# A change to a kernel

A Trainium2 kernel in raw Bass. Each change is traced through the code before it is run; then its result is given, and at the end why.

## The inputs

From the reference program:

~~~python
kernel_name = 'mk_conv_attn_hybrid_d2_conv_nhwc256_r2_672dbb'
~~~

The reference program's inputs, by name, type and shape:

~~~text
x: float32 [4, 32, 32, 128]
L0_conv_v_w: float32 [128, 256]
L0_conv_v_b: float32 [256]
L0_conv_qd_w: float32 [128, 144]
L0_conv_qd_b: float32 [144]
L0_conv_qs_w: float32 [128, 72]
L0_conv_qw_w: float32 [128, 72]
L0_conv_qw_b: float32 [72]
L0_conv_out_w: float32 [256, 128]
L0_conv_out_b: float32 [128]
L0_conv_prior: float32 [1, 1, 1, 1, 9, 2]
L0_conv_dscale: float32 [1, 1, 1, 8, 1, 1]
L1_attn_W_x: float32 [256, 128]
L1_attn_b_x: float32 [256]
L1_attn_W_slice: float32 [32, 32]
L1_attn_b_slice: float32 [32]
L1_attn_W_temp: float32 [1, 32]
L1_attn_b_temp: float32 [1]
L1_attn_W_out: float32 [128, 256]
L1_attn_b_out: float32 [128]
L1_ffn_Wr: float32 [128, 8]
L1_ffn_br: float32 [8]
L1_ffn_ln_g: float32 [8, 128]
L1_ffn_ln_b: float32 [8, 128]
L1_ffn_W1: float32 [8, 128, 512]
L1_ffn_b1: float32 [8, 512]
L1_ffn_W2: float32 [8, 512, 128]
L1_ffn_b2: float32 [8, 128]
~~~

## The kernel

This version passes the check below. Parts that the changes do not touch are left out, as marked.

~~~python
from contextlib import ExitStack
from collections import namedtuple
import concourse.bass as bass
from concourse import mybir
F32 = mybir.dt.float32
I32 = mybir.dt.int32
U32 = mybir.dt.uint32
ALU = mybir.AluOpType
ACT = mybir.ActivationFunctionType
AX = mybir.AxisListType.X
P = 128
B, HH, WW, C = 4, 32, 32, 128
N = HH * WW
NT = N // P
TILES = B * NT
G, GC, K = 8, 32, 9
NI, NU, NV = 2, 2, 3
# ... lines 18 to 32 left out
IMAGES_GROUPS = B * G
# ... lines 34 to 39 left out
HG, S, DH = 4, 32, 32
# ... lines 41 to 45 left out
TOP = 2
ROWS = TOP * NT + E - 1
TURNS = (ROWS + 3) // 4
CHUNKS = (0, 8, 16, ROWS)
RING = 4
GROUP_SLOTS = PARTS * len(CHUNK_SETS)
SLOTS = G * GROUP_SLOTS
LAST = IMAGES_GROUPS * GROUP_SLOTS
# ... lines 54 to 66 left out
PE_STEPS = {9: ("turn_tn",), 11: ("temps",), 16: ("logits0",), 17: ("logits1",), 18: ("logits2",), 19: ("logits3",),
            21: ("turn_e0",), 23: ("turn_e1",), 25: ("sums",), 26: ("eid",), 27: ("M",), 28: ("out",),
            35: ("turn_xt",), 36: ("router",),
# ... lines 70 to 76 stand in the diff
             32: ("normalise1",), 34: ("stats2",), 36: ("top",), 38: ("normalise2",), 40: ("gates",), 43: ("rows",),
             44: ("columns0",), 45: ("b2",), 46: ("columns1",), 47: ("columns2",)}
# ... lines 79 to 84 left out
PICK_SLOT, PICK_SLOTS = 89, 12
# ... lines 86 to 104 left out
x_away x_within x_ready y_away y_within y_ready a_summed a_taken a_lifted out_summed out_copied
# ... lines 106 to 111 left out
xn_ready xt_turned xt_copied router_summed router_chain exp_ready gate_chain gate_done gate_turned
gateT_copied b2_summed b2_added
sort_consts rows_zeroed own_chain ranks_summed rank_chain slots_ready tiles_ready columns_ready rows_sorted
# ... lines 115 to 120 stand in the diff
    return slot % 2 == 1 and (n < SLOTS or 8 < slot < 56)
LIFTED = [0]
for _n in range(LAST):
# ... lines 124 to 131 left out
def tile_of(b, slot):
    return [i for i in range(ROWS + 1) if tile_slots(b)[i] == slot]
def pick_slot(b):
    return LATE_PICK_SLOT if b == LATE else PICK_SLOT
# ... lines 136 to 143 left out
def share_of(slot, first, slots, count):
    at = slot - first
    return range(count * at // slots, count * (at + 1) // slots) if 0 <= at < slots else range(0)
def conv_attn_moe(nc, t_in, out):
    x_d = t_in["x"].rearrange("b h w c -> (b h w) c").rearrange("(b t p) c -> b p t c", t=NT, p=P)
    out_d = out.rearrange("b h w c -> (b h w) c").rearrange("(b t p) c -> b p t c", t=NT, p=P)
    with ExitStack() as ctx:
        def sb(name, shape, dt=F32):
            return ctx.enter_context(nc.sbuf_tensor(name, shape, dt))
        def sem(name):
            return ctx.enter_context(nc.semaphore(name))
# ... lines 155 to 163 stand in the diff
        head_mask = sb("head_mask", [P, P])
        head_pick = sb("head_pick", [P, P])
        wq = sb("wq", [C, COLS])
        wv = sb("wv", [C, G * GC])
# ... lines 168 to 171 left out
        outw = sb("outw", [P, G, C])
        outb_b = sb("outb_b", [P, C])
        boutb_b = sb("boutb_b", [P, C])
# ... lines 175 to 187 left out
        lnbT = sb("lnbT", [C, E])
        b1_turned = sb("b1_turned", [P, EJ])
        ring = sb("ring", [P, RING, 2, HID])
        b2 = sb("b2", [P, C])
        picked = sb("picked", [P, TOP * NT, C])
# ... lines 193 to 195 left out
        row_i = sb("row_i", [P, 2], I32)
        row_f = sb("row_f", [P, 1])
        pick = sb("pick", [P, NV])
# ... lines 199 to 205 stand in the diff
        full_tiles = sb("full_tiles", [P, E])
        x_tok = sb("x_tok", [P, TILES, C])
# ... lines 208 to 215 left out
        at = [0]
# ... lines 217 to 248 left out
        at[0] = 0
        tn_tok = part(NT * C).rearrange("p (t c) -> p t c", t=NT)
# ... lines 251 to 256 left out
        x_flat = xsb[:, :, :, :, :].rearrange("p d s v x -> p (d s v x)")
        y_flat = ysb[:, :, :, :, :].rearrange("p d s u y -> p (d s u y)")
# ... lines 259 to 262 left out
        at[0] = 0
        gateT = part(N)[:, 0:4 * P].rearrange("p (h n) -> p h n", n=P)
        xn_tok = part(NT * C).rearrange("p (t c) -> p t c", t=NT)
        xtT = part(N)
        row_base = part(NT * E).rearrange("p (t e) -> p t e", e=E)
        row_marks = part(TOP * NT * E).rearrange("p (c t e) -> p c t e", c=TOP, e=E)
# ... lines 269 to 271 left out
        assert at[0] <= REGION - ROWS * C - ROWS * P - 2 * HID
        at[0] = REGION - ROWS * C - ROWS * P - 2 * HID
        xsT = part(ROWS * P).rearrange("p (i n) -> p i n", i=ROWS)
# ... lines 275 to 282 stand in the diff
            vd[:, 0, :, :].rearrange("p x c -> p (x c)"), vd[:, 1, :, :].rearrange("p x c -> p (x c)"),
# ... lines 284 to 290 stand in the diff
            return xsT[:, i, :] if b < B - 1 else last_xsT[:, i, :]
        gn_stats = sb("gn_stats", [P, 2, 6])
# ... lines 293 to 302 left out
        norms = sb("norms", [P, NT, 4])
# ... lines 304 to 359 left out
        tiles_loaded = (s.tiles_loaded_0, s.tiles_loaded_1, s.tiles_loaded_2)
# ... lines 361 to 391 left out
        def _(sp):
            def load(dst, src, which="rest"):
                loads[which] += 1
                sp.dma_start(dst, src).then_inc(s.weights_loaded if which == "rest" else s.conv_weights_loaded, 16)
            def bc(ap, n, rows=P):
                return ap.rearrange("(o n) -> o n", o=1).broadcast_to([rows, n])
            def load_conv_weights():
# ... lines 399 to 412 left out
                sp.wait_ge(s.constants_made, EARLY_CLEAR)
                load(vbias[0:1, :], bc(t_in["L0_conv_v_b"], G * GC, 1), "conv")
            def load_other_weights():
# ... lines 416 to 423 left out
                load(boutb_b[:, :], bc(t_in["L1_attn_b_out"], C))
                load(bx_b[:, :], bc(t_in["L1_attn_b_x"], 256))
                with nc.allow_non_contiguous_dma(reason="bias columns of a few hundred numbers"):
# ... lines 427 to 431 left out
                load(wr[:, :], t_in["L1_ffn_Wr"])
# ... lines 433 to 442 stand in the diff
                for g in range(G):
                    sp.dma_start(values_dram[b][g].rearrange("(t p) c -> p t c", p=P),
                                 v_sb[:, :, g * GC:(g + 1) * GC]).then_inc(s.values_stored, 16)
            def store_rows(b):
                sp.wait_ge(s.rows_copied, TURN_STEPS * (b + 1))
                sp.dma_start(rows_dram[b], rowstage.rearrange("p g r n -> p (g r n)")).then_inc(s.rows_stored, 16)
            def load_rows_of(ig):
                b, g = ig // G, ig % G
                if ig == 2 or g == 0:
                    sp.wait_ge(s.rows_stored, 16 * (b + 1))
                if ig >= 4:
                    sp.wait_ge(s.x_away, len(CHUNK_SETS) * (ig - 1))
                    sp.wait_ge(s.y_ready, NU * len(CHUNK_SETS) * (ig - 1))
# ... lines 456 to 458 left out
            def load_values(ig):
                b, g = ig // G, ig % G
                if g == 0:
                    sp.wait_ge(s.values_stored, 16 * G * (b + 1))
                if ig >= 2:
                    sp.wait_ge(s.out_summed, ig - 1)
                for j in range(4):
                    sp.dma_start(vd[j * GRID:(j + 1) * GRID, ig % 2, :, :].rearrange("p x c -> p (x c)"),
                                 values_dram[b][g].rearrange("(y x) c -> y (x c)", x=GRID))\
                      .then_inc(values_loaded[ig % 2], 16)
# ... lines 469 to 474 stand in the diff
                    sp.wait_ge(s.tiles_ready, b + 1)
                if i >= RING:
                    sp.wait_ge(s.expert_summed, ROWS * b + i - RING + 1)
                elif b:
                    sp.wait_ge(s.expert_summed, ROWS * b)
                e = sp.value_load(owner_no[0:1, b % 2, i:i + 1], min_val=0, max_val=E - 1)
                sp.dma_start(ring_part(b, i, 0), t_in["L1_ffn_W1"][bass.ds(e, 1), :, :].rearrange("e d h -> d (e h)"))\
                  .then_inc(ring_loaded[r], 16)
                sp.dma_start(ring_part(b, i, 1).rearrange("p (j d) -> p j d", j=HJ),
                             t_in["L1_ffn_W2"][bass.ds(e, 1), :, :].rearrange("e (j p) d -> p (e j) d", p=P))\
                  .then_inc(ring_loaded[r], 16)
            def load_experts():
                sp.wait_ge(s.out_summed, IMAGES_GROUPS)
                for e in range(E):
                    sp.dma_start(resident[:, e, 0, :], t_in["L1_ffn_W1"][e]).then_inc(s.experts_resident, 16)
                    sp.dma_start(resident[:, e, 1, :].rearrange("p (j d) -> p j d", j=HJ),
                                 t_in["L1_ffn_W2"][e].rearrange("(j p) d -> p j d", p=P))\
                      .then_inc(s.experts_resident, 16)
            def load_rows(b):
# ... lines 494 to 502 stand in the diff
                if b:
                    sp.wait_ge(s.rows_picked, 16 * TOP * NT * b)
                sp.dma_start(expert_dram.rearrange("(i p) c -> p i c", p=P)[:, CHUNKS[q]:CHUNKS[q + 1], :],
                             row_chunk(b, q)).then_inc(s.expert_stored, 16)
            def work(b, slot):
# ... lines 508 to 511 left out
                    load_rows(b)
                for i in tile_of(b, slot):
# ... lines 514 to 521 stand in the diff
                if b == 0:
                    for image_no, step in prep_steps(SP_PREP, slot):
# ... lines 524 to 527 left out
                for b_, at in (works(b, slot) if b < B else tail_works(slot)):
                    work(b_, at)
            sp.dma_start(image(0), x_d[0]).then_inc(s.x_first_loaded, 16)
            load_conv_weights()
            for b in range(1, B):
                sp.dma_start(image(b), x_d[b]).then_inc(s.x_rest_loaded, 16)
# ... lines 534 to 548 left out
            sp.wait_ge(s.image_stored, 16 * B)
        @block.gpsimd
        def _(pl):
# ... lines 552 to 554 left out
            pl.affine_select(out=ident[:, :], in_=ident[:, :], compare_op=ALU.not_equal, fill=1.0, base=0,
                             pattern=[[-1, P]], channel_multiplier=1).then_inc(s.constants_made, 1)
            def block_diagonal(m, size, done):
                v = m[:, :].rearrange("p (a c) -> p a c", c=size)
                pl.affine_select(out=v, in_=v, compare_op=ALU.is_ge, fill=0.0, base=0,
                                 pattern=[[-size, P // size], [0, size]], channel_multiplier=1)\
                  .then_inc(s.constants_made, 1)
                pl.wait_ge(s.constants_made, done + 1)
                pl.affine_select(out=v, in_=v, compare_op=ALU.is_ge, fill=0.0, base=size - 1,
                                 pattern=[[size, P // size], [0, size]], channel_multiplier=-1)\
                  .then_inc(s.constants_made, 1)
            block_diagonal(gn_avg, GN_GROUP, 3)
            for d in range(2):
                pl.iota(pos_i[:, d, :].rearrange("p (w v k) -> p w v k", w=NI * NU, v=NV),
                        pattern=[[256, NI * NU], [1, NV], [0, K]], base=0, channel_multiplier=NV)\
                  .then_inc(s.constants_made, 1)
            pl.iota(row_i[:, :], pattern=[[0, 2]], base=0, channel_multiplier=1).then_inc(s.constants_made, 1)
            pl.iota(grid_i, pattern=[[1, GRID]], base=0, channel_multiplier=0).then_inc(s.constants_made, 1)
# ... lines 573 to 575 left out
            for u in range(NU):
                other = slice((1 - u) * NV * K, (2 - u) * NV * K)
                pl.memset(turn_in[:, :, 2 + u, :, other], 0.0).then_inc(s.constants_made, 1)
            pl.memset(xwide[:, N:N + 8], 0.0).then_inc(s.constants_made, 1)
# ... lines 580 to 583 left out
            for q in range(4):
                if q:
                    pl.wait_ge(s.constants_made, 18 + q)
# ... lines 587 to 600 stand in the diff
                c, t = m // NT, m % NT
                if m == 0:
                    pl.wait_ge(s.slots_ready, b + 1)
                    pl.wait_ge(s.xn_ready, b + 1)
                    pl.wait_ge(s.rows_zeroed, 16)
# ... lines 606 to 614 stand in the diff
                    if b:
                        pl.wait_ge(s.rows_added, TOP * NT * b)
                pl.indirect_dma_start(picked[:, m, :], None, expert_dram,
                                      bass.IndirectOffsetOnAxis(ap=row_no[:, b % 2, m:m + 1], axis=0))\
                  .then_inc(s.rows_picked, 16)
            def side(b, slot):
# ... lines 621 to 628 stand in the diff
                    wait_rows(pl, ig)
                if ch >= DEPTH:
                    pl.wait_ge(s.a_summed, PARTS * (ch - DEPTH + 1))
                pl.tensor_tensor(ysb[:, ch % DEPTH, 0:sets, NU - 1, :],
                                 rows_of(ig)[:, 1, first:first + sets].rearrange("p (s o) -> p s o", o=1)
                                 .broadcast_to([P, sets, GRID]),
                                 count[:, :].rearrange("p (o q) -> p o q", o=1).broadcast_to([P, sets, GRID]),
                                 ALU.subtract).then_inc(s.y_away, 1)
            def weigh(ch):
                ig, first, sets = chunk_of(ch)
                pl.wait_ge(s.y_within, ch + 1)
                for u in range(NU):
                    pl.tensor_tensor(ysb[:, ch % DEPTH, 0:sets, u, :], ysb[:, ch % DEPTH, 0:sets, NU - 1, :],
                                     rows_of(ig)[:, 2 + u, first:first + sets].rearrange("p (s o) -> p s o", o=1)
                                     .broadcast_to([P, sets, GRID]), ALU.mult).then_inc(s.y_ready, 1)
# ... lines 644 to 649 left out
            for n in range(LAST):
                ch, part_no = n // PARTS, n % PARTS
                if part_no == 0:
                    if ch + 3 < ALL_CHUNKS:
                        y_distances(ch + 3)
# ... lines 655 to 660 stand in the diff
        def _(pe):
            later_steps = [later for slot in range(SLOTS) for later in prep_steps(PE_PREP, slot)]
            def prepare(b, step):
                if b:
                    at = later_steps.index((b, step))
# ... lines 666 to 746 left out
            def products(n):
# ... lines 748 to 761 left out
                last.then_inc(s.a_summed, 1)
# ... lines 763 to 822 left out
            def wait_for_banks(b, slot):
# ... lines 824 to 836 left out
                for image_no, at in works(b, slot):
# ... lines 838 to 841 left out
                    for i in last_of([(tile_slots(image_no)[i], i) for i in range(ROWS + 1)], at):
                        pe.wait_ge(s.hidden_ready, ROWS * image_no + min(i + 1, ROWS))
                        pe.wait_ge(s.expert_copied, ROWS * image_no + i)
            def attend(b, step):
                woven = b < B - 1
                if step == "turn_tn":
# ... lines 848 to 850 left out
                    if b and woven:
                        pe.wait_ge(s.hidden_ready, ROWS * b)
                        pe.wait_ge(s.expert_copied, ROWS * b)
# ... lines 854 to 915 left out
                elif step == "turn_xt":
                    pe.wait_ge(s.en_chain, 4 * b + 3)
                    pe.wait_ge(s.attn_added, b + 1)
                    for t in range(NT):
                        last = pe.transpose(pcol(bank_of(b, 15), t), tn_tok[:, t, :], ident[:, :])
                    last.then_inc(s.xt_turned, 1)
                elif step == "router":
# ... lines 923 to 925 left out
                                         start=True, stop=True)
# ... lines 927 to 933 stand in the diff
                    pe.matmul(ps[:, bank, 0:NT * E], earlier[:, :], marks[:, 1:NT + 1, :].rearrange("p t e -> p (t e)"),
# ... lines 935 to 950 left out
            def turn_rows(b, q):
                pe.wait_ge(tiles_loaded[q // 2], 16 * (b + 1))
                pe.wait_ge(s.b2_added, b + 1)
                if q == 0 and b == B - 1:
                    pe.wait_ge(s.hidden_ready, ROWS * b)
                    pe.wait_ge(s.expert_copied, ROWS * b)
# ... lines 957 to 977 left out
            def finish(b, i):
                pe.wait_ge(s.hidden_ready, ROWS * b + i + 1)
                if b < B - 1:
                    if i:
                        pe.wait_ge(s.expert_copied, ROWS * b + i)
                elif i >= 2:
                    pe.wait_ge(s.expert_copied, ROWS * b + i - 1)
# ... lines 985 to 1052 left out
        def _(act):
            act.wait_ge(s.small_constants, 1)
            def prepare(b, step):
                if step == 0:
                    act.wait_ge(s.x_transposed, b + 1)
                    act.activation(xnorm, two(6), ACT.Copy).then_inc(s.x_copied, 1)
# ... lines 1059 to 1077 left out
                else:
# ... lines 1079 to 1085 left out
                    act.activation(rowstage[:, 2 * h:2 * h + 2, :, :].rearrange("p g r n -> p g (r n)"),
                                   ps[:, bank:bank + 2, 0:KINDS * SETS], ACT.Copy).then_inc(s.rows_copied, 1)
            def turn_weights():
                act.wait_ge(s.weights_turned, 1)
                act.activation(wxT[:, :], ps[:, 6, 0:256], ACT.Copy).then_inc(s.turned_copied, 1)
# ... lines 1091 to 1093 left out
                act.activation(lnbT[:, :], ps[:, 7, P + E:P + 2 * E], ACT.Copy).then_inc(s.ln_cols_copied, 1)
                act.activation(lngT[:, :], ps[:, 7, P:P + E], ACT.Copy).then_inc(s.ln_cols_copied, 1)
                act.activation(ws_bd, ps[:, 7, 0:P], ACT.Copy).then_inc(s.ln_cols_copied, 1)
                act.activation(b1_turned[:, :], ps[:, 7, 2 * P:2 * P + EJ], ACT.Copy).then_inc(s.ln_cols_copied, 1)
            def join_weights():
                act.wait_ge(s.weights_joined, 1)
                act.activation(wc[:, :], ps[:, 6, 0:2 * P], ACT.Copy).then_inc(s.joined_copied, 1)
                act.activation(wtc[:, :], ps[:, 6, 2 * P:2 * P + 2 * DH], ACT.Copy).then_inc(s.joined_copied, 1)
# ... lines 1102 to 1110 left out
            def spread_out(ig):
# ... lines 1112 to 1114 left out
                for m in range(4):
                    j, u = m // 2, m % 2
                    act.activation(osp[:, ig % 2, :, u, :].rearrange("p i (q r) -> p i q r", r=NA)
                                   [:, :, :, NV * j:NV * j + NV],
                                   ps[:, m, 0:NI * AM].rearrange("p (i q v) -> p i q v", i=NI, v=NV),
                                   ACT.Copy).then_inc(s.out_copied, 1)
            def lift(n):
                bank = PRODUCT_BANK[n % GROUP_SLOTS]
                first, m = first_column(n)
                act.wait_ge(s.a_summed, n + 1)
                act.activation(asb[:, :, :, first:first + m].rearrange("p x i m -> p i x m"),
                               ps[:, bank:bank + 2, 0:GRID * m].rearrange("p i (m x) -> p i x m", x=GRID),
                               ACT.Copy).then_inc(s.a_lifted, 1)
            def attend(b, step):
# ... lines 1129 to 1131 left out
                elif step == "tnT":
                    act.wait_ge(s.tn_turned, b + 1)
                    act.activation(tnT, two(bank_of(b, 0)), ACT.Copy).then_inc(s.tnT_copied, 1)
# ... lines 1135 to 1144 left out
                elif step in ("e0", "e1"):
                    h = int(step[-1])
                    act.wait_ge(s.e_turned, 2 * b + h + 1)
                    act.activation(own(b).e_tok[:, :, h * P:(h + 1) * P],
                                   two(bank_of(b, 10 + h)).rearrange("p (t c) -> p t c", t=NT),
                                   ACT.Copy).then_inc(s.e_copied, 1)
                elif step == "sums":
                    act.wait_ge(s.slice_sums, b + 1)
                    act.activation(own(b).sums, ps[:, bank_of(b, 12), 0:2 * P].rearrange("p (h n) -> p h n", h=2),
                                   ACT.Copy).then_inc(s.sums_copied, 1)
                elif step == "M":
                    act.wait_ge(s.M_summed, b + 1)
                    act.wait_ge(s.scale_done, b + 1)
                    for h in range(2):
                        act.activation(own(b).Msb[:, h, :], ps[:, bank_of(b, 13), h * P:(h + 1) * P], ACT.Copy,
                                       scale=a_sc[:, h:h + 1]).then_inc(s.M_copied, 1)
                elif step == "std1":
                    act.wait_ge(s.en_stats1, b + 1)
                    act.activation(f_sd[:, :], norms[:, :, 1], ACT.Sqrt, bias=eps_col[:, :]).then_inc(s.en_std1, 1)
                elif step == "std2":
                    act.wait_ge(s.en_stats2, b + 1)
                    act.activation(f_sd[:, :], norms[:, :, 3], ACT.Sqrt, bias=eps_col[:, :]).then_inc(s.en_std2, 1)
                elif step == "xt":
                    act.wait_ge(s.xt_turned, b + 1)
                    act.activation(xtT, two(bank_of(b, 15)), ACT.Copy).then_inc(s.xt_copied, 1)
# ... lines 1170 to 1175 stand in the diff
                    act.activation(gateT, ps[:, bank, 0:4 * P].rearrange("p (h n) -> p h n", n=P), ACT.Copy)\
                       .then_inc(s.gateT_copied, 1)
# ... lines 1178 to 1233 left out
        def _(dve):
            def chain(sem, ins, value):
                ins.then_inc(sem, 1)
                dve.wait_ge(sem, value)
# ... lines 1238 to 1283 left out
            def prepare(b, step):
# ... lines 1285 to 1293 left out
                elif step == 2:
# ... lines 1295 to 1299 left out
                    dve.scalar_tensor_tensor(gn_spread[:, :], gn_diff[:, :], gn_diff[:, :], gn_mv[:, 1:2],
                                             ALU.mult, ALU.add).then_inc(s.spread, 1)
# ... lines 1302 to 1316 left out
                elif step == 16:
                    dve.tensor_tensor(image(b), image(b), outb_b[:, :].rearrange("p (o c) -> p o c", o=1)
                                      .broadcast_to([P, NT, C]), ALU.add).then_inc(s.out_bias_added, 1)
# ... lines 1320 to 1380 left out
            def turn_weights():
# ... lines 1382 to 1384 left out
                dve.tensor_scalar(wt_bd, head_mask[:, :], wt_col[:, :], None, ALU.mult).then_inc(s.setup_done, 1)
            def join_weights():
                dve.wait_ge(s.weights_joined, 1)
                dve.tensor_scalar(bslice_col[:, :], ps[:, 7, 0:2], bslice_raw[:, :], -LOG_NEG_LOG_EPS, ALU.add, ALU.add)
                dve.tensor_tensor(btemp_col[:, :], btemp_col[:, :], ps[:, 7, 2:3], ALU.add).then_inc(s.biases_joined, 1)
            def x_distances(ch, grid):
# ... lines 1391 to 1393 left out
                if ch >= DEPTH:
                    dve.wait_ge(s.a_summed, PARTS * (ch - DEPTH + 1))
# ... lines 1396 to 1400 left out
            def y_ramp(ch, units=None):
# ... lines 1402 to 1406 left out
                else:
                    dve.scalar_tensor_tensor(v, v, 0.0, units.rearrange("p (o q) -> p o q", o=1)
                                             .broadcast_to([P, sets, GRID]), ALU.max, ALU.min).then_inc(s.y_within, 1)
            def take(n):
                bank = PRODUCT_BANK[n % GROUP_SLOTS]
                first, m = first_column(n)
                dve.wait_ge(s.a_summed, n + 1)
# ... lines 1414 to 1425 left out
            def attend(b, step):
# ... lines 1427 to 1447 left out
                elif step == "bout":
                    dve.wait_ge(s.tile_normalised, b + 1)
                    dve.tensor_tensor(img, img, boutb_b[:, :].rearrange("p (o c) -> p o c", o=1)
                                      .broadcast_to([P, NT, C]), ALU.add).then_inc(s.bout_added, 1)
# ... lines 1452 to 1460 left out
                elif step[:-1] == "logits":
# ... lines 1462 to 1465 left out
                    dve.tensor_tensor(half, half, ps[:, bank_of(b, 6 + i) + 1, :], ALU.mult).then_inc(s.logits_done, 1)
# ... lines 1467 to 1477 left out
                elif step == "norms":
# ... lines 1479 to 1484 left out
                    dve.tensor_tensor(a_sc[:, :], a_sc[:, :], a_rs[:, :], ALU.mult).then_inc(s.scale_done, 1)
                elif step == "bdE":
                    dve.wait_ge(s.eid_summed, b + 1)
                    dve.tensor_tensor(own(b).bdE, ps[:, bank_of(b, 12) + 1, 0:256].rearrange("p (h n) -> p h n", h=2),
                                      head_mask[:, :].rearrange("p (o n) -> p o n", o=1).broadcast_to([P, 2, P]),
                                      ALU.mult).then_inc(s.bdE_done, 1)
# ... lines 1491 to 1512 left out
                elif step == "stats2":
                    dve.wait_ge(s.en_chain, 4 * b + 3)
                    own_wait(dve)
                    for t in range(NT):
                        last = dve.bn_stats(f_stats[:, t, :], tn_tok[:, t, :])
                    chain(s.en_chain, last, 4 * b + 4)
                    own_wait(dve)
                    for t in range(NT):
                        last = dve.bn_aggr(norms[:, t, 2:4], f_stats[:, t, :])
                    last.then_inc(s.en_stats2, 1)
                elif step == "normalise2":
# ... lines 1524 to 1530 stand in the diff
                    find_top(b)
# ... lines 1532 to 1537 left out
                elif step == "b2":
                    dve.wait_ge(s.b2_summed, b + 1)
                    dve.tensor_tensor(img, img, two(bank_of(b, 19)).rearrange("p (t c) -> p t c", t=NT), ALU.add)\
# ... lines 1541 to 1558 left out
            def find_gates(b):
                dve.wait_ge(s.exp_ready, b + 1)
                chain(s.gate_chain, dve.tensor_scalar(g_den[:, :], g_e[:, :], 1.0, None, ALU.add), 8 * b + 1)
                if b >= 2:
                    dve.wait_ge(s.rows_added, TOP * NT * (b - 1))
# ... lines 1564 to 1569 left out
                chain(s.gate_chain, dve.tensor_tensor(marks[:, 1:NT + 1, :], chosen[:, 0, :, :], chosen[:, 1, :, :],
                                                      ALU.add), 8 * b + 5)
                chain(s.gate_chain, dve.tensor_tensor(by_two[:, 2:NT + 2, :], marks[:, 1:NT + 1, :], marks[:, 0:NT, :],
                                                      ALU.add), 8 * b + 6)
                chain(s.gate_chain, dve.tensor_tensor(by_four[:, 4:NT + 4, :], by_two[:, 2:NT + 2, :], by_two[:, 0:NT, :],
                                                      ALU.add), 8 * b + 7)
                dve.tensor_tensor(by_two[:, 2:NT + 2, :], by_four[:, 4:NT + 4, :], by_four[:, 0:NT, :], ALU.add)
                dve.tensor_tensor(gate[:, :, :], chosen[:, 0, :, :], along(g_w[:, b % 2, 0, :], E), ALU.mult)
                chain(s.gate_chain, dve.tensor_tensor(gate2[:, :, :], chosen[:, 1, :, :], along(g_w[:, b % 2, 1, :], E),
                                                      ALU.mult), 8 * b + 8)
                dve.tensor_tensor(gate[:, :, :], gate[:, :, :], gate2[:, :, :], ALU.add).then_inc(s.gate_done, 1)
            def find_rows(b):
# ... lines 1582 to 1588 stand in the diff
                chain(s.rank_chain, dve.tensor_tensor(tile_marks, before_e[:, :, :],
                                                      across(tile_count[:, :], E), ALU.mult), RC * b + 3)
                chain(s.rank_chain, dve.tensor_reduce(first_tile[:, :], tile_marks, AX, ALU.add), RC * b + 4)
                chain(s.rank_chain, dve.scalar_tensor_tensor(row_base, across(first_tile[:, :], NT), float(P),
                                                             sums[:, 0:NT, :], ALU.mult, ALU.add), RC * b + 5)
                chain(s.rank_chain, dve.tensor_tensor(
                    row_marks, chosen[:, :, :, :],
                    row_base.rearrange("p (o t) e -> p o t e", o=1).broadcast_to([P, TOP, NT, E]),
                    ALU.mult), RC * b + 6)
                chain(s.rank_chain, dve.tensor_reduce(row_f32[:, :], row_marks
                                                      .rearrange("p c t e -> p (c t) e"), AX, ALU.add), RC * b + 7)
                if b >= 2:
                    dve.wait_ge(s.rows_picked, 16 * TOP * NT * (b - 1))
# ... lines 1602 to 1605 left out
                dve.tensor_scalar(owner_no[:, b % 2, :], owner_f[:, :], -1.0, None, ALU.add).then_inc(s.tiles_ready, 1)
            def find_columns(b, step):
# ... lines 1608 to 1619 left out
                elif step == 1:
                    for j in range(HJ):
                        last = dve.tensor_tensor(owner_col[:, :, j, :], owner,
                                                 across(b1_turned[:, :].rearrange("p (e j) -> p e j", j=HJ)[:, :, j],
                                                        ROWS), ALU.mult)
                    chain(s.own_chain, last, CC * b + 5)
                else:
                    dve.tensor_reduce(b1_col[:, b % 2, :, :].rearrange("p i j -> p (i j)"), owner_col
                                      .rearrange("p i j e -> p (i j) e"), AX, ALU.add).then_inc(s.columns_ready, 1)
            def scale_rows(b, q):
                if q == 0:
                    dve.wait_ge(s.columns_ready, b + 1)
                dve.wait_ge(s.tiles_turned, TURNS * b + q + 1)
                for i in range(4 * q, min(4 * q + 4, ROWS)):
                    last = dve.tensor_scalar(turned_rows(b, i), ps[:, 6 + q % 2, i % 4 * P:(i % 4 + 1) * P],
                                             scale_col[:, b % 2, i:i + 1], shift_col[:, b % 2, i:i + 1], ALU.mult, ALU.add)
                last.then_inc(s.tiles_scaled, 1)
            def copy_rows(b, i):
                dve.wait_ge(s.expert_summed, ROWS * b + i + 1)
                dve.tensor_copy(rows_of_tile(b, i), ps[:, expert_bank(b, i), 0:C]).then_inc(s.expert_copied, 1)
            def copy_weights(i):
                if i == 0:
# ... lines 1642 to 1645 left out
                e = dve.value_load(owner_no[0:1, (B - 1) % 2, i:i + 1], min_val=0, max_val=E - 1)
                dve.tensor_copy(tail_ring[i % RING], resident[:, bass.ds(e, 1), :, :].rearrange("p e w n -> p (e w) n"))\
# ... lines 1648 to 1655 stand in the diff
                x1 = x_tok[:, b * NT + t, :]
                dve.scalar_tensor_tensor(x1, picked[:, m, :], g_w[:, b % 2, c, t:t + 1], x1, ALU.mult, ALU.add)\
                   .then_inc(s.rows_added, 1)
            def work(b, slot):
# ... lines 1660 to 1662 left out
                    scale_rows(b, q)
                if b == B - 1 and slot == TAIL_WEIGHT_SLOT:
                    for i in range(RING):
                        copy_weights(i)
                for i in tile_of(b, slot):
                    if i:
                        copy_rows(b, i - 1)
                        if b == B - 1 and i - 1 + RING < ROWS:
                            copy_weights(i - 1 + RING)
                for m in share_of(slot, add_slot(b), ADD_SLOTS, TOP * NT):
# ... lines 1673 to 1694 left out
            for n in range(LAST):
# ... lines 1696 to 1701 left out
                if n % PARTS == 0 and ch + 2 < ALL_CHUNKS:
                    dve.wait_ge(s.a_summed, n + 1)
# ... lines 1704 to 1729 left out
~~~

## The check

Each version is built for the chip and then run in the instruction-level simulator with its race detector on. The run must end, and the outputs must be finite and agree with the reference within bounds. A version can fail by a data race, a semaphore race, a deadlock, NaN or inf, wrong values, a read of memory that it has not written, or a refusal by the build. The simulator fills memory that was never written with NaN and refuses most reads of bytes that still belong to an earlier tile.

## Change 1, to the kernel above

~~~diff
--- before.py
+++ after.py
@@ -70,7 +70,7 @@
             43: ("ranks",), 44: ("turn_gate",), 45: ("b2",)}
 ACT_STEPS = {5: ("std",), 9: ("tnT",), 16: ("logits0",), 17: ("logits1",), 18: ("logits2",), 19: ("logits3", "exp0"),
              21: ("e0", "exp1"), 23: ("e1",), 25: ("sums",), 27: ("M",),
-             31: ("std1",), 35: ("xt",), 36: ("std2",), 38: ("exp",), 44: ("gateT",)}
+             31: ("std1",), 35: ("xt",), 36: ("std2",), 38: ("exp",), 42: ("xn",), 44: ("gateT",)}
 DVE_STEPS = {3: ("stats",), 6: ("normalise",), 8: ("bout",), 11: ("temps",), 12: ("recip0",), 14: ("recip1",),
              16: ("logits0",), 17: ("logits1", "max0"), 18: ("logits2",), 19: ("logits3", "max1"),
              23: ("diagonal",), 25: ("norms",), 26: ("bdE",), 28: ("add",), 29: ("stats1",),
@@ -115,6 +115,7 @@
 tiles_loaded_0 tiles_loaded_1 tiles_loaded_2 tiles_turned tiles_scaled
 ring_0 ring_1 ring_2 ring_3 experts_resident tail_weights_copied
 hidden_summed hidden_ready expert_summed expert_copied expert_stored rows_picked rows_added image_stored
+tokens_numbered last_zeroed xn_copied rows_scattered choices_loaded_0 choices_loaded_1
 """
 def lifted(n):
     slot = n % SLOTS
@@ -155,9 +156,12 @@
         s = namedtuple("Events", EVENTS.split())(*[sem(n) for n in EVENTS.split()])
         rows_loaded = (s.rows_even, s.rows_odd)
         values_loaded = (s.values_even, s.values_odd)
+        choices_loaded = (s.choices_loaded_0, s.choices_loaded_1)
         rows_dram = nc.dram_tensor("set_rows", [B, P, G * KINDS * SETS], F32, kind="Internal").ap()
         sorted_dram = nc.dram_tensor("sorted_rows", [ROWS * P, C], F32, kind="Internal").ap()
         expert_dram = nc.dram_tensor("expert_rows", [ROWS * P, C], F32, kind="Internal").ap()
+        last_dram = nc.dram_tensor("last_rows", [ROWS * P, C + 1], F32, kind="Internal").ap()
+        token_dram = nc.dram_tensor("token_rows", [TOP * N + P, C], F32, kind="Internal").ap()
         values_dram = nc.dram_tensor("group_values", [B, G, N, GC], F32, kind="Internal").ap()
         ident = sb("ident", [P, P])
         gn_avg = sb("gn_avg", [P, P])
@@ -199,7 +203,7 @@
         past = sb("past", [P, NA - 1])
         lane = sb("lane", [P, NA - 2])
         count = sb("count", [P, GRID])
-        zeros = sb("zeros", [P, P])
+        zeros = sb("zeros", [P, C + 1])
         ones = sb("ones", [P, P])
         earlier = sb("earlier", [P, P])
         before_e = sb("before_e", [P, E, E])
@@ -275,8 +279,9 @@
         hT = part(2 * HID).rearrange("p (r j n) -> p r j n", r=2, j=HJ)
         rows_in = region[:, REGION - ROWS * C:REGION].rearrange("p (i c) -> p i c", i=ROWS)
         assert at[0] <= REGION - ROWS * C
-        last_rows = x_flat[:, 0:ROWS * C].rearrange("p (i c) -> p i c", i=ROWS)
-        last_xsT = x_flat[:, ROWS * C:ROWS * (C + P)].rearrange("p (i n) -> p i n", i=ROWS)
+        last_rows = x_flat[:, 0:ROWS * (C + 1)].rearrange("p (i c) -> p i c", i=ROWS)
+        last_xsT = x_flat[:, ROWS * (C + 1):ROWS * (C + 1 + P)].rearrange("p (i n) -> p i n", i=ROWS)
+        last_xn = y_flat[:, 2 * N:2 * N + TOP * NT * (C + 1)].rearrange("p (m c) -> p m c", c=C + 1)
         resident = asb[:, :, :, :].rearrange("p x i n -> p (x i n)")[:, 0:E * 2 * HID]\
             .rearrange("p (e w n) -> p e w n", e=E, w=2)
         tail_ring = tuple(buffer.rearrange("p (w n) -> p w n", w=2) for buffer in (
@@ -284,7 +289,9 @@
             osp[:, 0, :, :, :].rearrange("p i u n -> p (i u n)")[:, 0:2 * HID],
             osp[:, 1, :, :, :].rearrange("p i u n -> p (i u n)")[:, 0:2 * HID]))
         def rows_of_tile(b, i):
-            return rows_in[:, i, :] if b < B - 1 else last_rows[:, i, :]
+            return rows_in[:, i, :] if b < B - 1 else last_rows[:, i, 0:C]
+        def normal_row(b, t):
+            return xn_tok[:, t, :] if b < B - 1 else last_xn[:, t, 0:C]
         def row_chunk(b, q):
             return (rows_in if b < B - 1 else last_rows)[:, CHUNKS[q]:CHUNKS[q + 1], :]
         def turned_rows(b, i):
@@ -433,10 +440,13 @@
                 load(br_b[:, :], bc(t_in["L1_ffn_br"], E))
                 for j in range(NT // 4):
                     load(b2[32 * j:32 * j + E, :], t_in["L1_ffn_b2"])
-                sp.wait_ge(s.sort_consts, 5)
+                sp.wait_ge(s.sort_consts, 6)
                 sp.dma_start(sorted_dram.rearrange("(i p) c -> p i c", p=P),
-                             zeros[:, :].rearrange("p (o c) -> p o c", o=1).broadcast_to([P, ROWS, C]))\
+                             zeros[:, 0:C].rearrange("p (o c) -> p o c", o=1).broadcast_to([P, ROWS, C]))\
                   .then_inc(s.rows_zeroed, 16)
+                sp.dma_start(last_dram.rearrange("(i p) c -> p i c", p=P),
+                             zeros[:, :].rearrange("p (o c) -> p o c", o=1).broadcast_to([P, ROWS, C + 1]))\
+                  .then_inc(s.last_zeroed, 16)
             def store_values(b):
                 sp.wait_ge(s.columns_biased, COLUMN_STEPS * b + 1)
                 sp.wait_ge(s.values_copied, (NT - 1) * (b + 1))
@@ -469,6 +479,13 @@
             def store_image(b):
                 sp.wait_ge(s.rows_added, TOP * NT * (b + 1))
                 sp.dma_start(out_d[b], image(b)).then_inc(s.image_stored, 16)
+            def load_choices():
+                sp.wait_ge(s.rows_scattered, 16 * ROWS)
+                sp.wait_ge(s.rows_added, TOP * NT * (B - 1))
+                for c in range(TOP):
+                    sp.dma_start(picked[:, c * NT:(c + 1) * NT, :],
+                                 token_dram.rearrange("(m p) c -> p m c", p=P)[:, c * NT:(c + 1) * NT, :])\
+                      .then_inc(choices_loaded[c], 16)
             def load_weights(b, i):
                 r, fills = ring_of(b, i)
                 if i == 0:
@@ -494,9 +511,10 @@
                 sp.wait_ge(s.rows_sorted, 16 * TOP * NT * (b + 1))
                 if b and b < B - 1:
                     sp.wait_ge(s.expert_stored, 16 * 3 * b)
+                source = sorted_dram if b < B - 1 else last_dram
                 for q in range(3):
                     sp.dma_start(row_chunk(b, q),
-                                 sorted_dram.rearrange("(i p) c -> p i c", p=P)[:, CHUNKS[q]:CHUNKS[q + 1], :])\
+                                 source.rearrange("(i p) c -> p i c", p=P)[:, CHUNKS[q]:CHUNKS[q + 1], :])\
                       .then_inc(tiles_loaded[q], 16)
             def store_rows_out(b, q):
                 sp.wait_ge(s.expert_copied, ROWS * b + CHUNKS[q + 1])
@@ -514,8 +532,10 @@
                     if i and i - 1 + RING < ROWS and b < B - 1:
                         load_weights(b, i - 1 + RING)
                     for q in range(3):
-                        if i == CHUNKS[q + 1]:
+                        if i == CHUNKS[q + 1] and b < B - 1:
                             store_rows_out(b, q)
+                    if i == ROWS and b == B - 1:
+                        load_choices()
                 if slot == (LATE_LAST_SLOT if b == LATE else LAST_SLOT):
                     store_image(b)
             def side(b, slot):
@@ -587,14 +607,16 @@
                 v = head_pick[:, :].rearrange("p (j g) -> p j g", g=S)
                 pl.affine_select(out=v, in_=v, compare_op=ALU.not_equal, fill=1.0, base=-32 * q,
                                  pattern=[[-S // HG, HG], [0, S]], channel_multiplier=1).then_inc(s.constants_made, 1)
-            pl.memset(zeros[:, :], 0.0).then_inc(s.sort_consts, 1)
+            pl.memset(zeros[:, 0:C], 0.0).then_inc(s.sort_consts, 1)
+            pl.iota(zeros[:, C:C + 1].bitcast(I32), pattern=[[0, 1]], base=TOP * N, channel_multiplier=1)\
+              .then_inc(s.sort_consts, 1)
             pl.memset(ones[:, :], 1.0).then_inc(s.sort_consts, 1)
             pl.memset(earlier[:, :], 1.0).then_inc(s.sort_consts, 1)
             pl.memset(by_two[:, :, :], 0.0)
             pl.memset(by_four[:, :, :], 0.0)
             pl.memset(marks[:, :, :], 0.0).then_inc(s.sort_consts, 1)
             pl.memset(reached[:, :, :], 0.0).then_inc(s.sort_consts, 1)
-            pl.wait_ge(s.sort_consts, 3)
+            pl.wait_ge(s.sort_consts, 4)
             pl.affine_select(out=earlier[:, :], in_=earlier[:, :], compare_op=ALU.is_gt, fill=0.0, base=0,
                              pattern=[[1, P]], channel_multiplier=-1).then_inc(s.sort_consts, 1)
             def sort_rows(b, m):
@@ -606,9 +628,26 @@
                     for q in range(3):
                         if b:
                             pl.wait_ge(tiles_loaded[q], 16 * b)
-                pl.indirect_dma_start(sorted_dram,
+                if b == B - 1 and m == 0:
+                    pl.wait_ge(s.tokens_numbered, 1)
+                    pl.wait_ge(s.last_zeroed, 16)
+                elif b == B - 1 and m == NT:
+                    pl.wait_ge(s.xn_copied, 1)
+                pl.indirect_dma_start(sorted_dram if b < B - 1 else last_dram,
                                       bass.IndirectOffsetOnAxis(ap=row_no[:, b % 2, m:m + 1], axis=0),
-                                      xn_tok[:, t, :], None).then_inc(s.rows_sorted, 16)
+                                      xn_tok[:, t, :] if b < B - 1 else last_xn[:, m, :], None)\
+                  .then_inc(s.rows_sorted, 16)
+            def number_tokens():
+                pl.wait_ge(s.a_summed, LAST)
+                pl.iota(last_xn[:, :, C:C + 1].bitcast(I32), pattern=[[P, TOP * NT], [0, 1]], base=0, channel_multiplier=1)\
+                  .then_inc(s.tokens_numbered, 1)
+            def scatter_rows(i):
+                if i in CHUNKS[0:3]:
+                    pl.wait_ge(tiles_loaded[CHUNKS.index(i)], 16 * B)
+                pl.wait_ge(s.expert_copied, ROWS * (B - 1) + i + 1)
+                pl.indirect_dma_start(token_dram,
+                                      bass.IndirectOffsetOnAxis(ap=last_rows[:, i, C:C + 1].bitcast(U32), axis=0),
+                                      last_rows[:, i, 0:C], None).then_inc(s.rows_scattered, 16)
             def pick_rows(b, m):
                 if m == 0:
                     pl.wait_ge(s.expert_stored, 16 * 3 * (b + 1))
@@ -621,8 +660,13 @@
                 for b_, at in (works(b, slot) if b < B else tail_works(slot)):
                     for m in share_of(at, SORT_SLOT, SORT_SLOTS, TOP * NT):
                         sort_rows(b_, m)
-                    for m in share_of(at, pick_slot(b_), PICK_SLOTS, TOP * NT):
-                        pick_rows(b_, m)
+                    if b_ == B - 1:
+                        for i in tile_of(b_, at):
+                            if i:
+                                scatter_rows(i - 1)
+                    else:
+                        for m in share_of(at, pick_slot(b_), PICK_SLOTS, TOP * NT):
+                            pick_rows(b_, m)
             def y_distances(ch):
                 ig, first, sets = chunk_of(ch)
                 if first == 0:
@@ -655,6 +699,7 @@
                     if ch + 2 < ALL_CHUNKS:
                         weigh(ch + 2)
                 side(n // SLOTS, n % SLOTS)
+            number_tokens()
             for slot in range(LAST_SLOT - TAIL_FIRST + 1):
                 side(B, slot)
         @block.tensor
@@ -927,7 +972,7 @@
                     last.then_inc(s.router_summed, 1)
                 elif step == "ranks":
                     pe.wait_ge(s.gate_done, b + 1)
-                    pe.wait_ge(s.sort_consts, 6)
+                    pe.wait_ge(s.sort_consts, 7)
                     bank = bank_of(b, 16)
                     pe.matmul(ps[:, bank, 0:(NT + 1) * E], ones[:, :], by_two[:, 1:NT + 2, :].rearrange("p t e -> p (t e)"),
                               start=True, stop=False, skip_group_check=True)
@@ -1170,6 +1215,11 @@
                 elif step == "exp":
                     act.wait_ge(s.router_chain, (2 * NT + 2) * (b + 1))
                     act.activation(g_e[:, :], g_d[:, :], ACT.Exp).then_inc(s.exp_ready, 1)
+                elif step == "xn":
+                    if b == B - 1:
+                        act.wait_ge(s.xn_ready, b + 1)
+                        act.activation(last_xn[:, NT:2 * NT, 0:C], last_xn[:, 0:NT, 0:C], ACT.Copy)\
+                           .then_inc(s.xn_copied, 1)
                 elif step == "gateT":
                     bank = bank_of(b, 18)
                     act.wait_ge(s.gate_turned, b + 1)
@@ -1524,7 +1574,7 @@
                     dve.wait_ge(s.en_std2, b + 1)
                     chain(s.en_ready, dve.reciprocal(norms[:, :, 3], f_sd[:, :]), b + 1)
                     for t in range(NT):
-                        last = dve.tensor_scalar(xn_tok[:, t, :], tn_tok[:, t, :], norms[:, t, 2:3], norms[:, t, 3:4],
+                        last = dve.tensor_scalar(normal_row(b, t), tn_tok[:, t, :], norms[:, t, 2:3], norms[:, t, 3:4],
                                                  ALU.subtract, ALU.mult)
                     last.then_inc(s.xn_ready, 1)
                 elif step == "top":
@@ -1582,7 +1632,7 @@
                 RC = 9
                 sums = ps[:, bank_of(b, 16), 0:(NT + 1) * E].rearrange("p (t e) -> p t e", e=E)
                 dve.wait_ge(s.ranks_summed, b + 1)
-                dve.wait_ge(s.sort_consts, 6)
+                dve.wait_ge(s.sort_consts, 7)
                 chain(s.rank_chain, dve.tensor_tensor(tile_marks, along(sums[:, NT, :], E),
                                                       across(full_tiles[:, :], E), ALU.is_gt), RC * b + 1)
                 chain(s.rank_chain, dve.tensor_reduce(tile_count[:, :], tile_marks, AX, ALU.add), RC * b + 2)
@@ -1648,8 +1698,11 @@
                    .then_inc(s.tail_weights_copied, 1)
             def add_rows(b, m):
                 c, t = m // NT, m % NT
+                if b == B - 1 and t == 0:
+                    dve.wait_ge(choices_loaded[c], 16)
+                elif m == 0:
+                    dve.wait_ge(s.rows_picked, 16 * TOP * NT * (b + 1))
                 if m == 0:
-                    dve.wait_ge(s.rows_picked, 16 * TOP * NT * (b + 1))
                     dve.wait_ge(s.b2_added, b + 1)
                 if c:
                     dve.wait_ge(s.rows_added, TOP * NT * b + t + 1)
~~~

### Trace

1. Hunks in order.
 - ACT_STEPS gains `42: ("xn",)`.
 - EVENTS gains `tokens_numbered`, `last_zeroed`, `xn_copied`, `rows_scattered` and two `choices_loaded`.
 - New DRAM: `last_dram` [ROWS*P, C+1] and `token_dram` [TOP*N+P, C].
 - `zeros` grows from 128 to 129 columns.
 - `last_rows` has 129 columns per tile, `last_xsT` moves up by ROWS, and `last_xn` is new in `y_flat`.
 - `rows_of_tile` and `normal_row` select columns 0:C for the last image.
 - SP: the zeroing waits on 6 and zeroes `last_dram` too, `load_choices` is new, `load_rows` changes its source, and the last image's `store_rows_out` is dropped.
 - GpSimd: an iota into `zeros`, the `sort_consts` renumbering, and new `sort_rows` source, destination and waits. `number_tokens` and `scatter_rows` are new, and picks are dropped for B-1.
 - PE and DVE wait on `sort_consts` 7. ACT copies `last_xn`. DVE `normalise2` and `add_rows` change.

2. `sort_consts`. The increments are now zeros 1, iota 2, ones 3, earlier 4, marks 5, reached 6 and affine 7. The affine waits on 4, so `earlier` is filled. SP waits on 6, which includes the iota, and PE and `find_rows` wait on 7, which includes the affine. GpSimd meets these without any help from SP. The memset writes columns 0:C and the iota writes column C, so they are disjoint. The printed waits are all consistent. Any other wait on this semaphore is in lines left out.

3. Token numbers. `pattern=[[P, TOP * NT], [0, 1]]` with multiplier 1 gives m*128+p: m=0 gives 0..127, m=7 gives 896..1023, m=15 gives 1920..2047. The padding column gets `base=TOP * N`, so 2048+p, up to 2175. `token_dram` has 2048+128 = 2176 rows, so no index is out of bounds. The integer bits sit in F32 memory and only pass through F32-to-F32 DMAs, which do not cast. As floats they are subnormals, not NaN. The bitcasts are 4 bytes to 4 bytes.

4. Who fills `last_xn` before the scatter? Columns 0:C of tiles 0..7 come from `normal_row` in DVE, followed by `xn_ready`. Tiles 8..15 come from the ACT copy, which waits `xn_ready, b + 1` and increments `xn_copied`. Column C comes from the iota. `sort_rows(3, 0)` waits for `slots_ready`, `xn_ready`, `tokens_numbered` and `last_zeroed`; m=8 waits for `xn_copied`. All 129 columns are written before each read.

5. Could the older y data still be in use under `last_xn`, elements 2048..4111 of `y_flat`? `number_tokens` waits `a_summed, LAST`, so PE has finished every product. For DVE, `normalise2` of the last image follows DVE's own last `take`, which waits `a_summed, n + 1` with n the last product. GpSimd's `weigh` feeds `y_ready`, which PE consumed. The old users are closed off. What else the tail keeps in `y_flat`, and the sizes of `xsb` and `ysb`, are in lines left out, so neither the overlap nor the bounds can be settled.

6. Loading sorted rows. `load_rows(3)` waits `rows_sorted, 16 * TOP * NT * 4` = 1024, the full total of all four images' 16 scatters, so no partial count can meet it. It fills `last_rows` from `last_dram` in three chunks, column C included. Is column C still valid at the scatter? `copy_rows` writes `rows_of_tile`, columns 0:C only. `scatter_rows` waits for `tiles_loaded` at i = 0, 8 and 16, each at 16*4 = 64, and for `expert_copied` 3*ROWS+i+1. Indices and data are both ready.

7. ACT step order. `xn` at slot 42 waits for DVE's slot 38 step; ACT's own `exp` is at 38 and `gateT` at 44. Nothing in `normalise2` needs ACT's step 42. That leaves no cycle here.

8. The return path. For B-1, `tile_of` gives i = 1..ROWS, so scatters 0..ROWS-1 are issued, and `load_choices` waits `rows_scattered, 16 * ROWS`, the full total. It also waits `rows_added` 16*3 = 48, so `picked` is free. DVE waits 16 on `choices_loaded[0]` at m=0 and on `choices_loaded[1]` at m=8. Each choice has its own semaphore. Token rows 0..2047 are each written by exactly one real row, so values read back are complete and correct. `expert_stored` loses its last three increments. The printed waits on it are `3 * b` in `load_rows` for b<B-1 and the one in `pick_rows`, which is no longer called for B-1. No printed wait is left hanging.

9. Are the scatters to `token_dram` disjoint from one another? Within one scatter, real rows have unique tokens and padding in partition p goes to 2048+p, so the indices are unique. Across scatters, the sorted space has ROWS*P rows with ROWS = 16+E-1, of which 2048 are real. The padding is therefore (E-1)*128 rows sharing 128 destinations. With more than two experts some destinations must be named twice. For example, two experts' last tiles that are both partly filled leave partition 127 empty in each, and both write row 2175.

10. What orders those two writes? `scatter_rows` waits for `tiles_loaded` and for `expert_copied` of its own tile, then issues. It has no wait on an earlier `rows_scattered`; the only wait on that semaphore is SP's, after all of them. Both DMAs go through the GpSimd queue. The Trainium skill's page on DMA says that two DMAs on the same queue are not ordered in their writes, and that only the completion semaphore orders them. The `expert_copied` waits space the issues, but a later tile's copy does not depend on an earlier scatter's completion. The two writes to row 2175 are unordered.

11. Contrast with `sort_rows`: its 16 scatters per image are unordered too, but each real row has a distinct sorted slot, so their written bytes are disjoint. The new scatters lack that property. The overlapped rows 2048..2175 are never read, since `load_choices` takes only 16 tiles, so values are unharmed. The fault, if reported, is a write-write race in DRAM. Whether the detector resolves indirect destinations to rows, or counts one queue as ordered, is not shown.

12. Weighing. Semaphore totals, indices, readiness of each operand and the return values close. The unseen sizes and tail residents of `xsb` and `ysb` remain a lesser risk. The one fault shown by printed lines is the shared padding rows of `token_dram`, written by several scatters with no completion wait between them. It occurs for any input with E above two. It stays harmless only if the detector does not see it. The forecast is a data race, held with moderate confidence.

Verdict before the run: it fails with a data race (chance of passing: 45 in 100).

### Result

The version failed with a data race.

~~~text
RaceCondition: Single-core race (core 0)
WRITE(token_rows) without proper synchronization with prior op WRITE(token_rows) that updates rows_scattered to 48, but this WRITE only waited on rows_scattered >= 0. Both are SDMA packets (numbered per (queue, engine) ring, over the whole run, in the order their producers registered them): prior is packet #106 on SWDGE queue 0 (qPoolDynamic) engine 8; current is packet #110 on SWDGE queue 0 (qPoolDynamic) engine 8: same ring (engine 8), but no packet from #106 up to (not including) #110 carries DMB or WB, and a bit on the later packet itself orders nothing before it. Remedy: DMB or WB on the  [cut]
Prior Instruction I-2809 :  PL DMACopy out=[dt.float32@token_rows_set:[[128, 2176], [1, 128]]] in=[dt.float32@xsb_set+258:[[6912, 128], [1, 128]], dt.uint32@xsb_set+386:[[6912, 128], [1, 1]], R[Pool_last_index_2807]] queue=qPoolDynamic mode=Copy oob_is_err=True cce_op=AluOpType.bypass single_packet=False ant_dge_precooked=False  update:S[rows_scattered]+=16
Current Instruction I-2823 :  PL DMACopy out=[dt.float32@token_rows_set:[[128, 2176], [1, 128]]] in=[dt.float32@xsb_set+516:[[6912, 128], [1, 128]], dt.uint32@xsb_set+644:[[6912, 128], [1, 1]], R[Pool_last_index_2821]] queue=qPoolDynamic mode=Copy oob_is_err=True cce_op=AluOpType.bypass single_packet=False ant_dge_precooked=False  update:S[rows_scattered]+=16
~~~

## Trying a fix

Steps 9 and 10 found it. Both packets write `token_rows`; the prior, ending at 48, is tile 2's scatter (source offset 258), the current tile 4's (516). The message is cut in its remedy. `scatter_rows` needs completion of earlier scatters before each issue.

~~~diff
--- before.py
+++ after.py
@@ -646,4 +646,6 @@
                     pl.wait_ge(tiles_loaded[CHUNKS.index(i)], 16 * B)
                 pl.wait_ge(s.expert_copied, ROWS * (B - 1) + i + 1)
+                if i:
+                    pl.wait_ge(s.rows_scattered, 16 * i)
                 pl.indirect_dma_start(token_dram,
                                       bass.IndirectOffsetOnAxis(ap=last_rows[:, i, C:C + 1].bitcast(U32), axis=0),
~~~

Scatter `i` now follows the full `16 * i` of its predecessors, so no two writes of a padding row are in flight together. The issued total is exactly `16 * i` at that wait, hence no partial count can meet it and it adds no cycle. SP still waits for `16 * ROWS`. The remaining risk is a later fault on the return path or in the space under `last_xn` that the first report hid; it weighs moderately. Chance of passing: 85 in 100.

The patched version passed the check.

The passing run confirms that completion waits between scatters end the race, and the check finds no second fault behind it; the patched version was not run on a chip. The patch cures the overlap but adds more order than needed: it holds back every scatter, though tiles without padding share no row, and gives up their overlap. Padding numbers unique per tile, with a larger `token_dram`, would be another place to mend.

## Why change 1 failed

The deciding rule comes from the message and agrees with the Trainium skill's DMA page: two writes through one ring are not ordered by the ring itself; here no barrier bit and no wait on the earlier completion stood between them. Before the change the last image made no such scatter. Its expert rows went out through `store_rows_out` in disjoint chunks and came back through `pick_rows`, which only reads `expert_dram`, and the scatters of `sort_rows` had distinct slots.

On a chip the shared rows 2048 to 2175 are never read: `load_choices` takes 16 tiles, rows 0 to 2047. By the code, only the checker objects. A chip was not run.

The trace in hindsight. Steps 9 and 10 decided it, and both hold. Recounted: indices reach 2175 in 2176 rows, `last_xn` spans elements 2048 to 4111, `rows_sorted` totals 1024, and `sort_consts` totals 7. The result settles step 11's doubt: the detector sees the indirect writes as conflicting and does not count the same ring as order between these two writes. Naming tiles 2 and 4 rather than neighbours makes row-level tracking likely. Steps 2 and 5 rested partly on left-out lines; the patched version leaves the waits on `sort_consts` and the place of `last_xn` as they were and passes, so the check finds no fault in either.

To carry over. When several indirect scatters are in flight into one DRAM tensor, check that every destination index is unique across the scatters, dummy rows for padding included, or that a wait on the earlier scatter's completion stands between any two that may name the same row; rows that nobody reads still count for the race detector.
